# A change to a kernel

A Trainium2 kernel in Tile. Each change is traced through the code before it is run; then its result is given, and at the end why.

## The inputs

From the reference program:

~~~python
kernel_name = 'mk_flamingo_gated_d2_seqx_r4_57d6a2'
~~~

The reference program's inputs, by name, type and shape:

~~~text
x: float32 [8, 512, 512]
ctx_2048: float32 [8, 64, 512]
mask_BxS2_bk0: bool [8, 64]
g_xattn: float32 [2]
g_ffn: float32 [2]
L0_xattn_Wq: float32 [512, 512]
L0_xattn_Wg: float32 [512, 512]
L0_xattn_bg: float32 [512]
L0_xattn_Wkv: float32 [1024, 512]
L0_xattn_Wo: float32 [512, 512]
L0_ffn_proj1: float32 [2048, 512]
L0_ffn_proj1_bias: float32 [2048]
L0_ffn_proj2: float32 [512, 2048]
L0_ffn_proj2_bias: float32 [512]
L0_ffn_gate_w: float32 [512, 8]
L1_ffn_gate_weight: float32 [32, 512]
L1_ffn_gate_up_proj: float32 [32, 384, 512]
L1_ffn_down_proj: float32 [32, 512, 192]
L1_ffn_merge_groups: int32 [32]
L1_ffn_dominant_experts: int32 [8]
~~~

## The kernel

This version passes the check below. Parts that the changes do not touch are left out, as marked.

~~~python
import math
from contextlib import ExitStack
from types import SimpleNamespace
import concourse.bass as bass
import concourse.tile as tile
from concourse import mybir
from concourse._compat import with_exitstack
from concourse.bass import ds, ts
from concourse.masks import make_identity
F32 = mybir.dt.float32
I32 = mybir.dt.int32
U8 = mybir.dt.uint8
# ... lines 13 to 16 left out
PSUM = bass.MemoryType.PSUM
P = 128
B, S, D = 8, 512, 512
M = 64
NT = S // P
NC = D // P
HD = 32
DFF = 2048
NF = DFF // P
E, G, I = 32, 8, 192
NJ = G * I // P
# ... lines 28 to 30 left out
H2 = 256
class Ordered:
    def __init__(self, tc, name, on):
        self._tc, self._engine, self._name, self._on = tc, getattr(tc.nc, name), name, on
# ... lines 35 to 68 left out
):
    in_order = {"tensor", "vector", "scalar", "gpsimd", "sync"}
    nc = SimpleNamespace(**{e: Ordered(tc, e, in_order) for e in in_order})
    stack = ctx.enter_context
    const = stack(tc.tile_pool(name="const", bufs=1))
    work = stack(tc.tile_pool(name="work", bufs=2))
    small = stack(tc.tile_pool(name="small", bufs=2))
    dram = stack(tc.tile_pool(name="dram", bufs=1, space=bass.MemoryType.DRAM))
    phase = ExitStack()
    awork = phase.enter_context(tc.tile_pool(name="attention", bufs=1))
    first = ExitStack()
    start = first.enter_context(tc.tile_pool(name="start", bufs=1))
    ps = phase.enter_context(tc.tile_pool(name="ps", bufs=4, space=PSUM))
    kvp = first.enter_context(tc.tile_pool(name="kvp", bufs=2, space=PSUM))
    bank = {"ps": ps}
    def psum(name):
        return bank["ps"].tile([P, 512], F32, tag="ps", name=name)
    idle_banks = []
    def acc_bank(name):
        if not idle_banks:
            return bank["acc"].tile([P, 2, H2], F32, tag="acc", name=name), None
        n = idle_banks.pop(0)
        return bank["acc"].tile([P, 2, H2], F32, tag=f"acc{n}", name=name, bufs=1), n
    def temp(name):
        return work.tile([P, 512], F32, tag="t2", name=name, bufs=8)
# ... lines 94 to 97 left out
        return work.tile([P, 2, H2], F32, tag="ring", name=name, bufs=RING)
    xs = {}
    between = {
        (ph, b): dram.tile([P, NT, D], F32, tag=f"x_{ph}_{b}", name=f"x_{ph}_{b}")
        for ph in ("ff0", "ff1")
        for b in range(B)
    }
    def load_x(ph, b):
        if ph == "xa0" and b % 4 == 3:
            t = awork.tile([P, NT, D], F32, tag="x4", name=f"x_{ph}{b}")
        else:
            t = work.tile([P, NT, D], F32, tag="x", name=f"x_{ph}{b}", bufs=3)
        if ph == "xa0":
            src = x[ts(b, S), :].rearrange("(t p) d -> p t d", p=P)
        else:
            src = between[ph, b]
        queue = nc.scalar if ph == "xa0" and b > 1 else nc.sync
        queue.dma_start(out=t, in_=src)
        xs[ph, b] = t
    stores = []
    def flush():
        while stores:
            store_x(*stores.pop(0))
    def store_x(ph, b):
        t = xs.pop((ph, b))
        if ph == "ff1":
            for i in range(NT):
                nc.sync.dma_start(out=out[ds(b * S + i * P, P), :], in_=t[:, i, :])
        else:
            nc.scalar.dma_start(out=between[{"xa0": "ff0", "ff0": "ff1"}[ph], b], in_=t)
# ... lines 128 to 131 left out
    def load_kv(what, at):
        for c in range(NC):
            t = ring(f"w_{what}{c}").rearrange("p n f -> p (n f)")
            nc.sync.dma_start(out=t, in_=wkv[ts(c, P), at : at + D])
# ... lines 136 to 146 left out
    for _ in range(6):
# ... lines 148 to 167 left out
    GATE = {"xa0": gate_xa0, "ff0": gate_ff0, "ff1": gate_ff1}
    def work_out_gates():
        nc.vector.tensor_scalar(bg_half, bg_sb, 0.5, None, ALU.mult)
        nc.scalar.activation(gates, gates_in, AF.Tanh)
        nc.vector.tensor_scalar(gates_half, gates, 0.5, None, ALU.mult)
    def combining(eng, w):
        sub = ALU.subtract
        eng.tensor_tensor(w[5], w[3], w[1], sub)
        yield
        eng.tensor_tensor(w[1], w[1], w[0], sub)
        yield
        eng.tensor_tensor(w[4], w[3], w[1], sub)
        yield
        eng.tensor_tensor(w[6], w[2], w[4], sub)
        yield
    def combine(eng, w):
        for _ in combining(eng, w):
            pass
    def open_attention(name):
        t = awork.tile([P, 7, 2, H2], F32, tag=name, name=name)
        return [t[:, k] for k in range(7)]
    w_q, w_g, w_o = (open_attention(n) for n in ("w_q", "w_g", "w_o"))
    for half in range(2):
        for j in range(2):
            rows = wq.rearrange("(c p) f -> p c f", p=P)
            nc.sync.dma_start(out=w_q[2 * half + j], in_=rows[:, ts(half, 2), ts(j, H2)])
    raw_g = []
    for c in range(NC):
        raw_g.append(ring(f"raw_g{c}").rearrange("p n f -> p (n f)"))
        nc.sync.dma_start(out=raw_g[c], in_=wg[ts(c, P), :])
    rows = wo.rearrange("(c h e) f -> c h e f", c=NC, h=NC)
    for j in range(2):
        for h in range(NC):
            nc.sync.dma_start(out=w_o[2 * (h // 2) + j][:, h % 2, :], in_=rows[:, h, :, ts(j, H2)])
    load_x("xa0", 1)
    def order_gate():
        for c in range(NC):
            t = raw_g[c].rearrange("p (c h e) -> p h c e", c=NC, h=NC)
            for j in range(2):
                dst = w_g[2 * (c // 2) + j][:, c % 2, :].rearrange("p (h c e) -> p h c e", h=2, c=NC)
# ... lines 208 to 217 stand in the diff
        for i in range(n)
        for q in range(7)
    }
    picked = []
    def pick_experts():
        for g in range(G):
            picked.append(nc.sync.value_load(de_sb[0:1, g : g + 1], min_val=0, max_val=E - 1))
    def pieces(lo, hi, cut):
        at = lo
        while at < hi:
            end = min(hi, (at // I + 1) * I, (at // cut + 1) * cut)
            yield at // I, at, end
            at = end
    def raw_p1(t, i):
        src = p1.rearrange("(c p) f -> p c f", p=P)
        for half in range(2):
            for j in range(2):
                nc.sync.dma_start(
                    out=t[2 * half + j],
                    in_=src[:, ts(half, 2), DFF // 2 * j + H2 * i : DFF // 2 * j + H2 * (i + 1)],
                )
    def raw_p2(t, i):
        src = p2.rearrange("(c p) f -> p c f", p=P)
        for half in range(2):
            for j in range(2):
                c = NF // 2 * half + 2 * i
                nc.sync.dma_start(out=t[2 * half + j], in_=src[:, c : c + 2, ts(j, H2)])
    def raw_gu(t, i):
        for g, lo, hi in pieces(H2 * i, H2 * (i + 1), H2):
            for j in range(2):
                at = j * I + lo - g * I
                for half in range(2):
                    nc.sync.dma_start(
                        out=t[2 * half + j][:, :, lo - H2 * i : hi - H2 * i],
                        in_=gu[ds(picked[g], 1), ts(half, H2), at : at + hi - lo].rearrange(
# ... lines 253 to 255 left out
    def raw_dn(t, i):
        for g, lo, hi in pieces(512 * i, 512 * (i + 1), P):
            c = lo // P - 4 * i
            for j in range(2):
                nc.sync.dma_start(
                    out=t[2 * (c // 2) + j][lo % P : (hi - 1) % P + 1, c % 2, :],
                    in_=dn[ds(picked[g], 1), lo - g * I : hi - g * I, ts(j, H2)].rearrange(
                        "o i h -> (o i) h"
                    ),
                )
    def build_weights(ph, tile7):
        todo = {
            "ff0": (("up", raw_p1, 4), ("down", raw_p2, 4)),
            "ff1": (("up", raw_gu, 6),),
        }[ph]
        todo = [(kind, raw, i) for kind, raw, n in todo for i in range(n)]
        def load(kind, raw, i):
# ... lines 273 to 278 stand in the diff
            following = load(*todo[n + 1]) if n + 1 < len(todo) else None
            yield from combining(nc.gpsimd, t)
            for q in range(7):
# ... lines 282 to 309 stand in the diff
        mv = small.tile([P, NT, 2], F32, tag="mv", name=f"mv_{tag}")
        if ph == "xa0":
            in_order.add("vector")
        for t in range(NT):
            st = small.tile([P, 6], F32, tag="st", name=f"st_{tag}_{t}")
            nc.vector.bn_stats(st, xb[:, t, :])
            nc.vector.bn_aggr(mv[:, t, :], st)
        if b:
            in_order.discard("vector")
        var = small.tile([P, NT], F32, tag="var", name=f"var_{tag}")
        nc.vector.tensor_scalar(var, mv[:, :, 1], LN_EPS, None, ALU.add)
        rstd = small.tile([P, NT], F32, tag="rstd", name=f"rstd_{tag}")
        nc.gpsimd.tensor_tensor(rstd, var, neg_half, ALU.pow)
        if ph == "xa0" or tag.startswith("ff1") or tag == "ff0_0":
            yield
        if tag.startswith("ff1"):
            yield
        xn = {}
        def norm(t):
            xn[t] = work.tile([P, D], F32, tag="xn", name=f"xn_{tag}_{t}")
            nc.vector.tensor_scalar(
                xn[t], xb[:, t, :], mv[:, t, 0:1], rstd[:, t : t + 1], ALU.subtract, ALU.mult
            )
        def turn(t):
# ... lines 334 to 336 left out
            at = t % 2 * 2 + t // 2 if tag.startswith("ff1") else t
            nc.scalar.copy(xnT[:, :, ts(at, P)], pt)
# ... lines 339 to 353 left out
    turned = [dram.tile([P, NC, M], F32, tag=f"turned{b}", name=f"turned_{b}") for b in range(B)]
    shares = [dram.tile([G * NT, P], F32, tag=f"shares{b}", name=f"shares_{b}") for b in range(B)]
    blocks = {}
    kv = {}
    def keys_values():
        ctxT, k, v, banks = {}, {}, {}, {}
# ... lines 360 to 362 left out
        def transposed(pair):
# ... lines 364 to 366 left out
            ctxT[pair] = start.tile([P, NC, P], F32, tag="ctxT", name=f"ctxT_{pair}", bufs=4)
            nc.scalar.copy(ctxT[pair], pt)
        def projected(what, pair):
            p = banks[what, pair] = psum(f"p{what}_{pair}")
# ... lines 371 to 374 left out
        def taken(what, pair):
            p = banks.pop((what, pair))
            if what == "k":
                k[pair] = start.tile([P, D], F32, tag="k", name=f"k_{pair}", bufs=2)
                features(k[pair], p, f"k_{pair}")
            else:
                nc.scalar.copy(v[pair % 2][:, :, 0:P], p.rearrange("p (c q) -> p c q", q=P))
        def summed(pair):
            p = [kvp.tile([P, NC, H2], F32, tag="kv", name=f"pkv_{2 * pair + r}") for r in range(2)]
            banks["s", pair] = p
            for c in range(NC):
                for r in range(2):
                    rows = ts(r, M)
                    nc.tensor.matmul(
                        p[r][:, c, 0 : P + HD],
                        lhsT=k[pair][rows, ts(c, P)],
                        rhs=v[pair % 2][rows, c, :],
# ... lines 392 to 394 left out
        def kept(pair):
            for r, p in enumerate(banks.pop(("s", pair))):
                b = 2 * pair + r
                summary = awork.tile([P, NC, HD], F32, tag=f"summary{b}", name=f"summary_{b}")
                copy = nc.vector.tensor_copy if r else nc.scalar.copy
                for h in range(NC):
                    copy(summary[ts(h, HD)], p[ts(h, HD), :, ts(h, HD)])
                ksum = awork.tile([P, NC, HD], F32, tag=f"ksum{b}", name=f"ksum_{b}")
                nc.vector.tensor_tensor(
                    ksum, p[:, :, P : P + HD], heads.unsqueeze(1).to_broadcast([P, NC, HD]), ALU.mult
# ... lines 405 to 410 left out
    def features(dst, src, tag):
        shape = [P, *src.shape[1:]]
# ... lines 413 to 415 left out
        nc.scalar.activation(e, src, AF.Relu, scale=-1.0)
# ... lines 417 to 422 left out
    def token_combinations(ph, b, xnT):
        s = work.tile([P, 4, 2, H2], F32, tag="S", name=f"S_{ph}_{b}", bufs=1)
        a11, a12 = xnT[:, 0:2, 0:H2], xnT[:, 2:4, 0:H2]
        a21, a22 = xnT[:, 0:2, H2:S], xnT[:, 2:4, H2:S]
# ... lines 427 to 431 left out
    def prep_ff0(b):
        xnT = yield from normed("ff0", b, f"ff0_{b}")
        xb = xs["ff0", b]
# ... lines 435 to 438 left out
    def cross_attention(b):
        xb = xs["ff1", b]
        c2 = hpool.tile([P, D], F32, tag="ctx", name=f"ctxd_{b}", bufs=2)
# ... lines 442 to 452 left out
        ctxT = hpool.tile([P, NC, M], F32, tag="ctxdT", name=f"ctxdT_{b}", bufs=2)
# ... lines 454 to 550 left out
        for _ in range(4):
# ... lines 552 to 563 left out
    def spread_share(b, i):
        t = hpool.tile([P, 2, S], F32, tag="share", name=f"share_{b}_{i}", bufs=3)
        rows = shares[b].rearrange("(g t) q -> g (t q)", t=NT)
# ... lines 567 to 573 left out
    ORDER = (1, 2, 6, 5, 7, 4, 3)
    SLOT = {1: 0, 2: 2, 3: 3, 4: 6, 5: 1, 6: 4, 7: 5}
    BANK = {1: "x", 6: "x", 7: "x", 4: "x", 5: "w", 3: "w", 2: "z"}
    OPENS, CLOSES = (1, 5, 2), (4, 3, 2)
    class Unit:
        banks: dict
        order, head = ORDER, 5
# ... lines 581 to 592 left out
    class Up(Unit):
        kind = "up"
        def __init__(self, ph, b, i):
            self.ph, self.b, self.i, self.tag = ph, b, i, f"{ph}_{b}_{i}"
            self.banks, self.numbers, self.s = {}, {}, {}
# ... lines 598 to 617 left out
        def after(self, m, p):
# ... lines 619 to 624 left out
            if m == 6:
                held = "scalar" in in_order
                in_order.add("scalar")
                for _ in self.first:
                    pass
                if not held:
                    in_order.discard("scalar")
            if m == 7:
                self.rest(self.part(2, 2, self.banks["w"], self.s[7]))
            if m == 4:
                self.rest(self.part(2, 1, p, None))
            if m == 3:
                self.rest(self.part(1, 2, p, self.s[6]))
        def rest(self, part):
            for _ in part:
                pass
    inner = {}
    def combine_inner(at, prefix=""):
        a11, a12, a21, a22, s1, s2 = (inner[prefix + k][:, at, :] for k in INNER)
        nc.vector.tensor_tensor(s1, a21, a22, ALU.add)
        nc.vector.tensor_tensor(s2, s1, a11, ALU.subtract)
        nc.vector.tensor_tensor(a21, a11, a21, ALU.subtract)
    INNER = ("a11", "a12", "a21", "a22", "s1", "s2")
    def open_inner(ph, b, n):
        for k in INNER:
            inner[k] = hpool.tile([P, n, H2], F32, tag=k, name=f"{k}_{ph}_{b}")
    class Ff0Up(Up):
        def part(self, r, c, p, s):
            if (r, c) == (1, 1) and self.i == 0:
                open_inner("ff0", self.b, NF // 2)
            h = inner[f"a{r}{c}"][:, ts(self.i, 2), :]
            if s is not None:
                nc.vector.tensor_tensor(h, p, s, ALU.add)
                p = h
            yield
            for n in range(2):
                f = NF // 2 * (c - 1) + 2 * self.i + n
                nc.scalar.activation(h[:, n, :], p[:, n, :], AF.Gelu, bias=b1_sb[:, f : f + 1])
            if (r, c) == (1, 2):
                combine_inner(ts(self.i, 2))
    FF1_UNITS = (1, 0, 3, 2, 5, 4)
    class Ff1Up(Up):
        def part(self, r, c, p, s):
            if (r, c) == (1, 1):
                if self.i == FF1_UNITS[0]:
                    open_inner("ff1", self.b, NJ // 2)
                self.g = {}
            if c == 1:
                g = halves(temp(f"g{r}_{self.tag}"))
                th = halves(temp(f"th{r}_{self.tag}"))
                if s is not None:
                    nc.vector.tensor_tensor(g, p, s, ALU.add)
                    p = g
                yield
                nc.scalar.activation(th, p, AF.Tanh, scale=0.5)
                nc.vector.scalar_tensor_tensor(g, th, 1.0, p, ALU.add, ALU.mult)
                share = spread_of[self.b, self.i][:, :, ts(r - 1, H2)]
                nc.vector.tensor_tensor(g, g, share, ALU.mult)
                self.g[r] = g
                if r == 2:
                    h = inner["a2" + "12"[self.i % 2]][:, ts(self.i // 2, 2), :]
                    nc.vector.tensor_tensor(h, self.up22, g, ALU.mult)
            else:
                h = inner[f"a{r}" + "12"[self.i % 2]][:, ts(self.i // 2, 2), :]
                u = halves(temp(f"up{r}_{self.tag}"))
                nc.vector.tensor_tensor(u, p, s, ALU.add)
                if r == 2:
                    self.up22 = u
                else:
                    nc.vector.tensor_tensor(h, u, self.g[1], ALU.mult)
                    if self.i % 2 == 0:
                        combine_inner(ts(self.i // 2, 2))
    class Down(Unit):
        kind, i, prefix = "down", 0, ""
        def __init__(self, ph, b, chunks):
            self.ph, self.b, self.chunks, self.tag, self.banks = ph, b, chunks, f"{ph}_{b}_down", {}
            self.numbers = {}
        def product(self, m, p):
            names = {1: "a11", 2: "a12", 4: "a22", 5: "s1", 6: "s2", 7: "a21", 3: "s2"}
            if m == 1:
                self.inner = {k: inner[self.prefix + k] for k in INNER}
            a = self.inner[names[m]]
            w = self.weights(m)
            for k in range(self.chunks):
                for t in range(2):
                    nc.tensor.matmul(
                        p[:, t, :],
                        lhsT=a[:, k, ts(t, P)],
                        rhs=w[k // 2][:, k % 2, :],
                        **self.mark(m, 2 * k + t),
                    )
        def after(self, m, p):
            xb = xs[self.ph, self.b]
            parts = {1: (1, 1), 2: (1, 1), 6: (1, 2), 7: (2, 2), 4: (2, 1), 3: (1, 2)}
            todo = [(parts[m], p)] if m in parts else []
            if m == 7:
                todo.append(((2, 2), self.banks["w"]))
            for (r, c), src in todo:
                dst = xb[:, ts(r - 1, 2), ts(c - 1, H2)]
                nc.vector.scalar_tensor_tensor(dst, src, GATE[self.ph], dst, ALU.mult, ALU.add)
            if m == 6:
                s2, a12 = self.inner["s2"], self.inner["a12"]
                nc.vector.tensor_tensor(s2, a12, s2, ALU.subtract)
# ... lines 728 to 740 stand in the diff
            if m in self.OPENS:
                two = [acc_bank(f"{name}{k}_{self.tag}") for k in range(2)]
                self.banks[name] = [t.rearrange("p n (h q) -> p (n h) q", q=P) for t, _ in two]
                self.numbers[name] = [n for _, n in two]
            self.product(m, self.banks[name])
# ... lines 746 to 821 stand in the diff
            super().__init__("xa0", b, 0)
            self.tag = f"q{b}"
            self.q = aunits.tile([P, NC, S], F32, tag="q", name=f"q_{b}", bufs=2)
        def weights(self, m):
            return (w_q[SLOT[m]],)
        def part(self, r, c, p, s):
            t = halves(temp(f"qs{r}{c}_{self.tag}"))
            if s is not None:
                nc.vector.tensor_tensor(t, p, s, ALU.add)
            else:
                nc.scalar.copy(t, p)
            p = t
            yield
            features(self.q[:, ts(c - 1, 2), ts(r - 1, H2)], p, f"{r}{c}_{self.tag}")
    class GUp(Up):
        def __init__(self, b):
            super().__init__("xa0", b, 1)
            self.tag = f"g{b}"
            self.th = aunits.tile([P, NC, S], F32, tag="th", name=f"th_{b}")
        def weights(self, m):
            return (w_g[SLOT[m]],)
        def part(self, r, c, p, s):
            dst = self.th[:, ts(c - 1, 2), ts(r - 1, H2)]
            if s is not None:
                nc.vector.tensor_tensor(dst, p, s, ALU.add)
                p = dst
            yield
            for n in range(2):
                f = 2 * (c - 1) + n
                nc.scalar.activation(dst[:, n, :], p[:, n, :], AF.Tanh, bias=bg_half[:, f : f + 1], scale=0.5)
    over = {}
    def denominators(b, q):
        pd = psum(f"pd_{b}")
        for c in range(NC):
            nc.tensor.matmul(pd[ts(c, HD), :], lhsT=kv[b][1][:, c, :], rhs=q[:, c, :], start=True, stop=True)
            in_order.add("tensor")
        in_order.discard("tensor")
        z = temp(f"z_{b}")
        nc.vector.tensor_scalar(z, pd, ATT_EPS, None, ALU.add)
        yield
        for r in range(2):
            nc.vector.reciprocal(z[:, ts(r, H2)], z[:, ts(r, H2)])
            yield
        over[b] = dram.tile([P, S], F32, tag=f"over{b}", name=f"over_{b}")
        nc.sync.dma_start(out=over[b], in_=z)
        yield
    def spread(b):
        rows = over[b].rearrange("(c h k) t -> c k h t", c=NC, k=8)
        over[b] = aunits.tile([P, NC, S], F32, tag="over", name=f"spread_{b}")
        for c in range(NC):
            nc.sync.dma_start(out=over[b][ts(c, HD)], in_=rows[c, 0].partition_broadcast(HD))
    def gated(b, th, half):
        for h in (2 * half, 2 * half + 1):
            nc.vector.scalar_tensor_tensor(
                th[:, h, :], th[:, h, :], 1.0, over[b][:, h, :], ALU.add, ALU.mult
            )
    def numerators(b, q):
        summary = kv[b][0]
        pn = [psum(f"pn{h}_{b}") for h in range(NC)]
        in_order.add("tensor")
        for c in range(NC):
            for h in range(NC):
                rows = ts(h, HD)
                nc.tensor.matmul(
                    pn[h][ts(c, HD), :], lhsT=summary[rows, c, :], rhs=q[rows, c, :], start=True, stop=True
                )
        return pn
    def attended(b, th, pn):
        if b < B - 1:
            a = aunits.tile([P, 2, 2, 2, H2], F32, tag="a", name=f"a_{b}")
# ... lines 892 to 895 left out
        for h in range(NC):
            nc.vector.tensor_tensor(
                a[:, :, h // 2, h % 2, :], halves(th[:, h, :]), halves(pn[h]), ALU.mult
            )
        for k in ("s1", "s2"):
            inner["x" + k] = aunits.tile([P, 2, H2], F32, tag=k, name=f"{k}_xa0_{b}")
        for r in range(2):
            for c in range(2):
                inner[f"xa{r + 1}{c + 1}"] = a[:, r, c]
        combine_inner(slice(0, 2), "x")
    class ODown(Down):
        def __init__(self, b):
            super().__init__("xa0", b, 2)
            self.prefix = "x"
# ... lines 910 to 912 left out
    def steps(units, late=late):
        for u in units:
            for n, m in enumerate(u.order[: u.head]):
                yield u, m
                if n == 0:
                    yield from late
                    late.clear()
            late.extend((u, k) for k in u.order[u.head :])
    work_list = (
        [("xa0", b, prep_xa0(b)) for b in range(B)]
        + [("ff0", b, prep_ff0(b)) for b in range(B)]
        + [("ff1", b, prep_ff1(b)) for b in range(B)]
# ... lines 925 to 950 left out
    next(prep)
# ... lines 952 to 955 left out
    next(prep)
    kept(0)
    next(prep)
    next(prep)
# ... lines 960 to 963 left out
    combine(nc.vector, w_q)
# ... lines 965 to 972 left out
    next(prep)
    summed(3)
    kept(3)
    for _ in prep:
        pass
    set_aside()
    first.close()
    bank["acc"] = phase.enter_context(tc.tile_pool(name="acc", bufs=4, space=PSUM, reuse_waits="tile"))
    aunits = phase.enter_context(tc.tile_pool(name="attention_units", bufs=1, reuse_waits="tile"))
    in_order -= {"tensor", "vector", "scalar"}
    builder = build_weights("ff0", lambda name: [ring(f"raw_{name}_{q}") for q in range(7)])
    done = None
    ticks = iter(range(10**6))
    def tick():
        if next(ticks) % 3 == 2:
            next(builder, None)
    for b in range(B):
        prep = work_list[b + 1][2]
        if b == B // 2 + 1:
            nc.vector.tensor_scalar(b2_sb, b2_sb, gate_ff0, None, ALU.mult)
        q = QUp(b)
        for n, (u, m) in enumerate(steps([q])):
            u.step(m)
            if done and n in (1, 3):
                gated(done[0], done[2], n // 2)
            if b == B - 1 and n == 1:
                load_x("ff0", 0)
# ... lines 1000 to 1002 left out
        if done:
            attended(done[0], done[2], numerators(*done[0:2]))
        g = GUp(b)
        den = denominators(b, q.q)
        for n, (u, m) in enumerate(steps([g])):
# ... lines 1008 to 1010 left out
            if n == 1:
                if b + 2 < B:
                    load_x("xa0", b + 2)
                elif b + 1 == B:
                    load_x("ff0", 1)
            if b == B - 1 and n > 3:
                next(den, None)
            if n == 3 or n > 3 and not done:
                some(prep)
        if not done:
            for _ in den:
                pass
            spread(b)
        if b == B - 1:
            for _ in den:
                pass
            spread(b)
            pn = numerators(b, q.q)
        for n, (u, m) in enumerate(steps([ODown(done[0])] if done else [])):
            u.step(m)
            in_order.discard("tensor")
            if b < B - 1:
                next(den, None)
                if n == 6:
                    spread(b)
            elif n in (1, 2):
                gated(b, g.th, n - 1)
            elif n == 4:
                attended(b, g.th, pn)
            if n in ((0, 1, 3, 5) if b < B - 1 else (4, 5, 6)):
                some(prep)
            tick()
        for _ in prep:
            pass
        done = b, q.q, g.th
    for _ in builder:
# ... lines 1047 to 1054 stand in the diff
    for n in range(B, 3 * B):
        plan += [(u, m, n) for u, m in steps(units_of(*work_list[n][0:2]), later)]
    plan += [(u, m, 3 * B - 1) for u, m in later]
    ring_w = {}
# ... lines 1059 to 1070 stand in the diff
                continue
            key = (u.ph, u.kind, u.b, u.i, m)
            ring_w[key] = []
            for i in [u.i] if u.kind == "up" else range(u.chunks // 2):
                t = ring(f"w_{u.ph}_{u.kind}_{u.b}_{i}_{m}")
# ... lines 1076 to 1085 stand in the diff
    for _ in range(RING):
        next(loads)
    for u, m in [*steps([ODown(B - 1)]), *late]:
        u.step(m)
    late.clear()
    flush()
    phase.close()
    bank.update(
        ps=stack(tc.tile_pool(name="ff_ps", bufs=3, space=PSUM, reuse_waits="tile")),
        acc=stack(tc.tile_pool(name="ff_acc", bufs=1, space=PSUM, reuse_waits="tile")),
    )
    idle_banks += range(5)
    hpool = stack(tc.tile_pool(name="inner", bufs=1, reuse_waits="tile"))
    router_sb = hpool.tile([P, NC, E], F32, tag="router_w", name="router_sb")
    nc.gpsimd.dma_start(out=router_sb, in_=router.rearrange("(c p) e -> p c e", p=P))
    of_group = hpool.tile([P, G, E], F32, tag="of_group", name="of_group")
    mg_i = hpool.tile([P, E], I32, tag="mg_i", name="mg_i")
    nc.gpsimd.dma_start(out=mg_i, in_=mg.rearrange("e o -> o e").partition_broadcast(P))
    mg_f = hpool.tile([P, E], F32, tag="mg_f", name="mg_f")
    def groups():
        nc.vector.tensor_copy(mg_f, mg_i)
        for g in range(G):
# ... lines 1108 to 1124 stand in the diff
    for u, m, n in plan:
        if n != at:
            if n == 2 * B:
                in_order.clear()
            if at is not None and n < 3 * B:
                for _ in work_list[n][2]:
# ... lines 1131 to 1138 stand in the diff
        for _ in range(tiles_of(u, m)):
            next(loads, None)
# ... lines 1141 to 1159 stand in the diff
        if n == B + 2 and k == 10:
            groups()
        if k == 20 and n + 2 < 3 * B:
            load_x(*work_list[n + 2][0:2])
        prep = work_list[n + 1][2]
        if held:
            if u.kind == "down" and u.b == work_list[n][1] and m == u.order[ahead]:
                for _ in prep:
                    pass
            continue
        ahead = 1 if n < 2 * B else 3
        until = sum(p == n for _, _, p in plan) - 7 + ahead
        count = steps_of(*work_list[n + 1])
        if k * count // until > (k - 1) * count // until:
            held = next(prep, None) == "last"
    while pending:
        pending.pop(0)()
    flush()
def kernel(**inputs):
    import numpy as np
    import concourse.bacc as bacc
    from concourse.bass_utils import run_bass_kernel_spmd
    a = {k: np.asarray(v) for k, v in inputs.items()}
    laid_out = {
# ... lines 1184 to 1194 left out
        "b1": a["L0_ffn_proj1_bias"].reshape(NF, P).T,
# ... lines 1196 to 1205 left out
    for name, v in laid_out.items():
        v = np.ascontiguousarray(v)
        arrays[f"in_{name}"] = v
        args.append(
            nc.dram_tensor(f"in_{name}", v.shape, U8 if v.dtype == bool else mybir.dt.from_np(v.dtype), kind="ExternalInput").ap()
        )
    args.append(nc.dram_tensor("out", (B * S, D), F32, kind="ExternalOutput").ap())
# ... lines 1213 to 1216 left out
~~~

## The check

Each version is built for the chip and then run in the instruction-level simulator with its race detector on. The run must end, and the outputs must be finite and agree with the reference within bounds. A version can fail by a data race, a semaphore race, a deadlock, NaN or inf, wrong values, a read of memory that it has not written, or a refusal by the build. The simulator fills memory that was never written with NaN and refuses most reads of bytes that still belong to an earlier tile. Tile gives a tile its slot at its first write; tiles of one tag take their slots in the order in which the code first writes them, while other ready work may be reordered; a deadlock over slots is found when the kernel is built.

## Change 1, to the kernel above

~~~diff
--- before.py
+++ after.py
@@ -208,10 +208,16 @@
                 nc.scalar.copy(dst, t[:, ts(j, 2)])
         combine(nc.gpsimd, w_g)
         combine(nc.gpsimd, w_o)
-    SPLIT_ORDER = (2, 4, 1, 6, 5, 7, 3)
+    SPLIT_ORDER = {"ff0": (1, 4, 2, 6, 5, 7, 3), "ff1": (2, 4, 1, 6, 5, 7, 3)}
+    SPLIT_CHUNKS = {"ff0": NF // 4, "ff1": NJ // 4}
     SPLIT_INNER = (1, 2, 4, 5, 6, 7, 3)
-    SPLIT_CHUNKS = NJ // 4
-    stream = dram.tile([P, 7, 7, SPLIT_CHUNKS, P], F32, tag="stream", name="stream")
+    SPLIT_SLOT = {1: 0, 6: 1, 2: 2, 3: 3, 4: 4, 5: 5, 7: 6}
+    ONCE = 2
+    stream = {
+        ph: dram.tile([P, 7, 7, n, P], F32, tag=f"stream_{ph}", name=f"stream_{ph}")
+        for ph, n in SPLIT_CHUNKS.items()
+    }
+    streamed = set()
     store = {
         (ph, kind, i, q): dram.tile([P, 2, H2], F32, tag=f"{ph}_{kind}{i}_{q}", name=f"{ph}_{kind}{i}_{q}")
         for ph, kind, n in (("ff0", "up", 4), ("ff0", "down", 4), ("ff1", "up", 6))
@@ -273,6 +279,15 @@
             t = tile7(f"{ph}_{kind}{i}")
             raw(t, i)
             return t
+        if ph == "ff1":
+            for kind, raw, i in todo:
+                t = load(kind, raw, i)
+                yield
+                yield from in_twos(combining(nc.gpsimd, t))
+                for q in range(7):
+                    nc.sync.dma_start(out=store[ph, kind, i, q], in_=t[q])
+                yield
+            return
         t = load(*todo[0])
         yield
         for n, (kind, raw, i) in enumerate(todo):
@@ -282,28 +297,38 @@
                 nc.sync.dma_start(out=store[ph, kind, i, q], in_=t[q])
             yield
             t = following
-        if ph == "ff1":
-            yield from build_stream(tile7)
-    def build_stream(tile7):
-        place = [SPLIT_ORDER.index(m) for m in (1, 5, 2, 3, 6, 7, 4)]
-        for i in range(SPLIT_CHUNKS):
-            t = tile7(f"ff1_down{i}")
-            w = [t[k] for k in place]
-            raw_dn(w, i)
-            yield
-            yield from combining(nc.gpsimd, w)
-            t = buildp_view(t)
-            more = buildp_view(tile7(f"ff1_split{i}"))
-            m = {
-                1: t[:, :, 0, 0], 5: t[:, :, 0, 1], 2: t[:, :, 1, 0], 3: t[:, :, 1, 1],
-                6: more[:, :, 0, 0], 7: more[:, :, 0, 1], 4: more[:, :, 1, 0],
-            }
-            for dst, a, b in ((7, 3, 5), (5, 5, 1), (6, 3, 5), (4, 2, 6)):
-                nc.gpsimd.tensor_tensor(m[dst], m[a], m[b], ALU.subtract)
+    def in_twos(steps):
+        for n, _ in enumerate(steps):
+            if n % 2:
                 yield
-            for n, k in enumerate(SPLIT_INNER):
-                nc.sync.dma_start(out=stream[:, :, n, i, :], in_=m[k])
-            yield
+    def build_stream(ph, raw, tile7):
+        place = [SPLIT_ORDER[ph].index(m) for m in (1, 5, 2, 3, 6, 7, 4)]
+        for i in range(SPLIT_CHUNKS[ph]):
+            t = tile7(f"{ph}_down{i}")
+            w = [t[:, k] for k in place]
+            raw(w, i)
+            yield
+            yield from in_twos(combining(nc.gpsimd, w))
+            b = t.rearrange("p k n (h q) -> p k n h q", q=P)
+            b11, b12, b21, b22 = (b[:, :, n, h] for n in range(2) for h in range(2))
+            def keep(m, w):
+                nc.sync.dma_start(out=stream[ph][:, :, SPLIT_INNER.index(m), i, :], in_=w)
+            sub = ALU.subtract
+            for m, w in ((1, b11), (2, b21), (3, b22)):
+                keep(m, w)
+            yield
+            nc.gpsimd.tensor_tensor(b12, b12, b11, sub)
+            keep(5, b12)
+            yield
+            nc.gpsimd.tensor_tensor(b22, b22, b12, sub)
+            keep(6, b22)
+            yield
+            nc.gpsimd.tensor_tensor(b21, b21, b22, sub)
+            nc.gpsimd.tensor_tensor(b11, b22, b11, sub)
+            keep(4, b21)
+            keep(7, b11)
+            yield
+        streamed.add(ph)
     def normed(ph, b, tag):
         xb = xs[ph, b]
         xnT = work.tile([P, NC, S], F32, tag="xnT", name=f"xnT_{tag}")
@@ -728,13 +753,13 @@
             if m == 3:
                 stores.append((self.ph, self.b))
     class SplitDown(Unit):
-        kind, i = "down", 0
-        order, head = SPLIT_ORDER, 6
+        kind, i, head = "down", 0, 6
         BANK = {2: "z", 4: "v", 1: "x", 6: "x", 7: "x", 5: "w", 3: "w"}
         OPENS, CLOSES = (2, 4, 1, 5), (2, 4, 7, 3)
         NAMES = {1: "a11", 2: "a12", 4: "a22", 5: "s1", 6: "s2", 7: "a21", 3: "s2"}
-        def __init__(self, ph, b, chunks):
-            self.ph, self.b, self.chunks, self.tag, self.banks = ph, b, chunks, f"{ph}_{b}_down", {}
+        def __init__(self, ph, b):
+            self.ph, self.b, self.tag, self.banks = ph, b, f"{ph}_{b}_down", {}
+            self.chunks, self.order = SPLIT_CHUNKS[ph], SPLIT_ORDER[ph]
             self.combined, self.numbers = {}, {}
         def step(self, m):
             name = self.BANK[m]
@@ -746,76 +771,110 @@
             self.after(m, self.banks[name])
             if m in self.CLOSES:
                 idle_banks.extend(self.numbers[name])
+            n = self.order.index(m) + 1
+            if n < 7:
+                self.combine(self.order[n])
         def quarters(self, m):
             a = inner[self.NAMES[m]].rearrange("p (k n) (t q) -> p t n k q", n=2, q=P)
-            return {f"{t + 1}{n + 1}": a[:, t, n] for t in range(2) for n in range(2)}
+            return [a[:, t, n] for t in range(2) for n in range(2)]
         def combine(self, m):
-            a = self.quarters(m)
-            s = second.tile([P, 4, self.chunks, P], F32, tag="split", name=f"split{m}_{self.tag}", bufs=2)
-            nc.vector.tensor_tensor(s[:, 0], a["21"], a["22"], ALU.add)
-            nc.vector.tensor_tensor(s[:, 1], s[:, 0], a["11"], ALU.subtract)
-            nc.vector.tensor_tensor(s[:, 2], a["11"], a["21"], ALU.subtract)
-            nc.vector.tensor_tensor(s[:, 3], a["12"], s[:, 1], ALU.subtract)
+            a11, a12, a21, a22 = self.quarters(m)
+            s = [
+                splits.tile([P, self.chunks, P], F32, tag="split", name=f"split{m}{k}_{self.tag}", bufs=7)
+                for k in range(4)
+            ]
+            nc.vector.tensor_tensor(s[0], a21, a22, ALU.add)
+            nc.vector.tensor_tensor(s[1], s[0], a11, ALU.subtract)
+            nc.vector.tensor_tensor(s[2], a11, a21, ALU.subtract)
+            nc.vector.tensor_tensor(s[3], a12, s[1], ALU.subtract)
             self.combined[m] = s
         def product(self, m, p):
-            a, s = self.quarters(m), self.combined.pop(m)
+            (a11, a12, _, a22), s = self.quarters(m), self.combined.pop(m)
             w = ring_w[self.ph, self.kind, self.b]
-            operand = {1: a["11"], 2: a["12"], 4: a["22"], 5: s[:, 0], 6: s[:, 1], 7: s[:, 2], 3: s[:, 3]}
+            operand = {1: a11, 2: a12, 4: a22, 5: s[0], 6: s[1], 7: s[2], 3: s[3]}
+            opened = set() if m in self.OPENS else {0, 1}
             for n, k in enumerate(SPLIT_INNER):
                 for c in range(self.chunks):
-                    at = (SPLIT_ORDER.index(m) * 7 + n) * self.chunks + c
+                    at = (self.order.index(m) * 7 + n) * self.chunks + c
+                    bank, place = divmod(SPLIT_SLOT[k], 4)
                     nc.tensor.matmul(
-                        p[n // 4][:, n % 4, :],
+                        p[bank][:, place, :],
                         lhsT=operand[k][:, c, :],
                         rhs=w[at // 4][:, ts(at % 4, P)],
-                        start=m in self.OPENS and n % 4 == 0 and c == 0,
+                        start=bank not in opened,
                         stop=True,
                         skip_group_check=True,
                     )
+                    opened.add(bank)
+        def joined(self, m):
+            def onto(k, by):
+                return lambda: nc.vector.tensor_tensor(m(k), m(k), m(by), ALU.add)
+            rows = slice(SPLIT_SLOT[2], SPLIT_SLOT[3] + 1), slice(SPLIT_SLOT[4], SPLIT_SLOT[5] + 1)
+            first = m(slice(SPLIT_SLOT[1], SPLIT_SLOT[6] + 1))
+            ops = [onto(6, 1), onto(7, 6), onto(6, 5)]
+            ops.append(lambda: nc.vector.tensor_tensor(m(rows[0]), m(rows[0]), first, ALU.add))
+            return [*ops, onto(4, 7), onto(5, 7)], [m(r) for r in rows]
+        def gated(self, dst, src):
+            nc.vector.scalar_tensor_tensor(dst, src, GATE[self.ph], dst, ALU.mult, ALU.add)
+        def at_once(self, m, p, parts):
+            t = [temp(f"part{m}{k}_{self.tag}").rearrange("p (s q) -> p s q", q=P) for k in range(2)]
+            nc.scalar.copy(t[0], p[0])
+            nc.scalar.copy(t[1][:, 0:3], p[1][:, 0:3])
+            def places(k):
+                if isinstance(k, slice):
+                    return t[k.start // 4][:, k.start % 4 : k.start % 4 + 2].rearrange("p s q -> p (s q)")
+                return t[SPLIT_SLOT[k] // 4][:, SPLIT_SLOT[k] % 4]
+            ops, rows = self.joined(places)
+            for op in ops:
+                op()
+            xb = xs[self.ph, self.b]
+            for r, c in parts:
+                for n in range(2):
+                    self.gated(xb[:, 2 * (r - 1) + n, ts(c - 1, H2)], rows[n])
         def after(self, m, p):
-            if m == SPLIT_ORDER[0]:
-                t = second.tile([P, 7, 4, P], F32, tag="sums", name=f"sums_{self.tag}")
-                self.sums = {(r + 1, c + 1): t[:, :, 2 * r + c, :] for r in range(2) for c in range(2)}
-                self.all_sums = t
+            if m == 6:
+                nc.vector.tensor_tensor(inner["s2"], inner["a12"], inner["s2"], ALU.subtract)
+            if self.ph == "ff0":
+                parts = {1: [(1, 1)], 2: [(1, 1)], 4: [(2, 1)], 6: [(1, 2)], 3: [(1, 2)], 5: [(2, 2)]}
+                self.at_once(m, p, parts.get(m, [(2, 2), (2, 1)]))
+                if m == 3:
+                    stores.append((self.ph, self.b))
+                return
+            if m == self.order[0]:
+                self.sums = second.tile([P, 4, 7, P], F32, tag="sums", name=f"sums_{self.tag}")
             def first(part):
-                nc.scalar.copy(self.sums[part][:, 0:4], p[0])
-                nc.scalar.copy(self.sums[part][:, 4:7], p[1][:, 0:3])
+                nc.scalar.copy(self.sums[:, part, 0:4], p[0])
+                nc.scalar.copy(self.sums[:, part, 4:7], p[1][:, 0:3])
             def more(part):
                 for at, src in ((slice(0, 4), p[0]), (slice(4, 7), p[1][:, 0:3])):
-                    dst = self.sums[part][:, at]
+                    dst = self.sums[:, part, at]
                     nc.vector.tensor_tensor(dst, src, dst, ALU.add)
             if m in (2, 4, 6, 5):
-                first({2: (1, 1), 4: (2, 1), 6: (1, 2), 5: (2, 2)}[m])
+                first({2: 0, 4: 2, 6: 1, 5: 3}[m])
             if m == 7:
-                more((2, 2))
-                more((2, 1))
+                more(3)
+                more(2)
             if m in (1, 3):
-                more({1: (1, 1), 3: (1, 2)}[m])
-            if m == 6:
-                nc.vector.tensor_tensor(inner["s2"], inner["a12"], inner["s2"], ALU.subtract)
+                more({1: 0, 3: 1}[m])
             last = self.b == B - 1
             if m == 3:
-                pending.extend(self.whole(0, 1) if last else self.whole(None, None))
+                pending.extend(self.whole(m, slice(1, 2) if last else slice(0, 4)))
             if m == 1 and last:
-                pending.extend(self.whole(0, 0))
+                pending.extend(self.whole(m, slice(0, 1)))
             if m == 7 and last:
-                pending.extend(self.whole(1, None))
-        def whole(self, r, c):
-            x5 = xs[self.ph, self.b].rearrange("p (t r) (c h q) -> p t h (r c) q", t=2, c=2, q=P)
-            at = slice(0, 4) if r is None else ts(r, 2) if c is None else ds(2 * r + c, 1)
-            m = {k: self.all_sums[:, n, at] for n, k in enumerate(SPLIT_INNER)}
-            def onto(k, by):
-                return lambda: nc.vector.tensor_tensor(m[k], m[k], m[by], ALU.add)
-            def out_of(k, t, h):
-                dst = x5[:, t, h, at]
-                return lambda: nc.vector.scalar_tensor_tensor(dst, m[k], GATE[self.ph], dst, ALU.mult, ALU.add)
-            def done():
-                if (r, c) in ((None, None), (0, 1)):
-                    stores.append((self.ph, self.b))
-            return [
-                onto(6, 1), out_of(1, 0, 0), out_of(2, 0, 0), onto(5, 6), out_of(5, 0, 1), out_of(3, 0, 1),
-                out_of(5, 1, 1), out_of(7, 1, 1), onto(7, 6), out_of(7, 1, 0), out_of(4, 1, 0), done,
-            ]
+                pending.extend(self.whole(m, slice(2, 4)))
+        def whole(self, m, at):
+            def places(k):
+                if isinstance(k, slice):
+                    return self.sums[:, at, k].rearrange("p a s q -> p a (s q)")
+                return self.sums[:, at, SPLIT_SLOT[k]]
+            ops, rows = self.joined(places)
+            x4 = xs[self.ph, self.b].rearrange("p (t r) (c y) -> p t (r c) y", t=2, c=2)
+            for n in range(2):
+                ops.append(lambda n=n: self.gated(x4[:, n, at], rows[n]))
+            if m == 3:
+                ops.append(lambda: stores.append((self.ph, self.b)))
+            return ops
     class QUp(Up):
         ph, i = "xa0", 0
         def __init__(self, b):
@@ -1047,8 +1106,8 @@
         pass
     def units_of(ph, b):
         if ph == "ff0":
-            return [Ff0Up(ph, b, i) for i in range(4)] + [Down(ph, b, NF // 2)]
-        return [Ff1Up(ph, b, i) for i in FF1_UNITS] + [SplitDown(ph, b, NJ // 4)]
+            return [Ff0Up(ph, b, i) for i in range(4)] + [Down(ph, b, NF // 2) if b < ONCE else SplitDown(ph, b)]
+        return [Ff1Up(ph, b, i) for i in FF1_UNITS] + [SplitDown(ph, b)]
     pending = []
     later = []
     plan = []
@@ -1059,12 +1118,13 @@
     def load_steps():
         for u, m, _ in plan:
             if isinstance(u, SplitDown):
-                flat = stream.rearrange("p a b c q -> p (a b c q)")
+                assert u.ph in streamed
+                flat = stream[u.ph].rearrange("p a b c q -> p (a b c q)")
                 w = ring_w.setdefault((u.ph, u.kind, u.b), [])
-                while 4 * len(w) < (SPLIT_ORDER.index(m) + 1) * 7 * SPLIT_CHUNKS:
+                while 4 * len(w) < (u.order.index(m) + 1) * 7 * u.chunks:
                     at = 4 * P * len(w)
                     t = ring(f"w_{u.ph}_{u.kind}_{u.b}_{len(w)}").rearrange("p n f -> p (n f)")
-                    n = min(4 * P, 49 * SPLIT_CHUNKS * P - at)
+                    n = min(4 * P, 49 * u.chunks * P - at)
                     nc.sync.dma_start(out=t[:, 0:n], in_=flat[:, at : at + n])
                     w.append(t)
                     yield
@@ -1076,10 +1136,10 @@
                 nc.sync.dma_start(out=t, in_=store[u.ph, u.kind, i, SLOT[m]])
                 ring_w[key].append(t)
                 yield
-    down_of = {u.b: u for u, _, _ in plan if isinstance(u, SplitDown)}
+    down_of = {(u.ph, u.b): u for u, _, _ in plan if isinstance(u, SplitDown)}
     def tiles_of(u, m):
         if isinstance(u, SplitDown):
-            n, of = SPLIT_ORDER.index(m), 7 * SPLIT_CHUNKS
+            n, of = u.order.index(m), 7 * u.chunks
             return -(-of * 7 // 4) - of * 6 // 4 if n == 6 else of * (n + 1) // 4 - of * n // 4
         return 1 if u.kind == "up" else u.chunks // 2
     loads = load_steps()
@@ -1108,17 +1168,20 @@
             nc.vector.tensor_scalar(of_group[:, g, :], mg_f, float(g), None, ALU.is_equal)
     in_order &= {"sync"}
     build = ExitStack()
-    buildp = build.enter_context(tc.tile_pool(name="build", bufs=2, reuse_waits="tile"))
-    seven = {}
-    def build_tiles(name):
-        t = buildp.tile([P, 7, 2, H2], F32, tag="build", name=f"build_{name}")
-        parts = [t[:, q] for q in range(7)]
-        seven[id(parts[0])] = t
-        return parts
-    def buildp_view(parts):
-        return seven[id(parts[0])].rearrange("p k n (h q) -> p k n h q", q=P)
+    splits = stack(tc.tile_pool(name="splits", bufs=1, reuse_waits="tile"))
+    buildp = build.enter_context(tc.tile_pool(name="build", bufs=1, reuse_waits="tile"))
+    def build_tile(name):
+        return buildp.tile([P, 7, 2, H2], F32, tag="build", name=f"build_{name}")
     pick_experts()
-    builder = build_weights("ff1", build_tiles)
+    again = build_stream("ff0", raw_p2, build_tile)
+    def build_second():
+        def seven(name):
+            t = build_tile(name)
+            return [t[:, q] for q in range(7)]
+        yield from build_weights("ff1", seven)
+        yield from build_stream("ff1", raw_dn, build_tile)
+    builder = build_second()
+    ticks = 0
     def steps_of(ph, b, _):
         return 5 if ph == "ff0" else 24
     at, held = None, False
@@ -1131,8 +1194,7 @@
                     pass
             at, k, held = n, 0, False
         if n == 2 * B and k == 0:
-            for _ in builder:
-                pass
+            assert next(builder, None) is None and "ff1" in streamed
             build.close()
             second = stack(tc.tile_pool(name="second", bufs=1, reuse_waits="tile"))
         u.step(m)
@@ -1141,19 +1203,19 @@
         for _ in range(4):
             if pending:
                 pending.pop(0)()
-        if isinstance(u, Ff1Up) and u.i == FF1_UNITS[-1]:
-            if m in (2, 7):
-                down_of[u.b].combine({2: 2, 7: 4}[m])
-            if m == 3:
-                down_of[u.b].combine(1)
-        if isinstance(u, SplitDown) and m in (4, 1, 6, 5, 7):
-            u.combine(SPLIT_ORDER[SPLIT_ORDER.index(m) + 1])
+        if isinstance(u, Ff1Up) and u.i == FF1_UNITS[-1] and m == 2:
+            down_of["ff1", u.b].combine(2)
+        if isinstance(u, Ff0Up) and u.i == 3 and m == 7 and u.b >= ONCE:
+            down_of["ff0", u.b].combine(1)
         k += 1
         if k == 6:
             flush()
         if u.kind == "up" and u.ph == "ff1" and m == 5 and u.i < 4:
             spread_share(u.b, FF1_UNITS[FF1_UNITS.index(u.i) + 2])
-        if k % 4 == 0:
+        ticks += 1
+        if ticks % 2 == 0 and "ff0" not in streamed:
+            next(again, None)
+        elif ticks % 4 == 0:
             next(builder, None)
         if n + 1 == 3 * B:
             continue
~~~

### Trace

1. Hunks in order.
 - `SPLIT_ORDER`, `SPLIT_CHUNKS` and `stream` become per-phase dicts (chunks: ff0 4, ff1 3). `SPLIT_SLOT` (PSUM place per inner product), `ONCE` and `streamed` are new.
 - `build_weights` gets a serial ff1 branch. `build_stream(ph, raw, tile7)` works in place in one build tile.
 - `SplitDown`: per-instance `order` and `chunks`; `combine` makes four `splits` tiles (tag "split", bufs=7) and is called from `step`; `product` places by `SPLIT_SLOT`; `joined`, `at_once` and `whole` rebuild the sums.
 - `units_of` uses `SplitDown` for ff0 when b >= 2. `load_steps`, `down_of` and `tiles_of` follow the phase.
 - Pools: `splits` added, `build` bufs 2→1, split tiles moved out of `second`. `again`, `builder` and `ticks` are paced anew.

2. Weight algebra, outer level. `place` follows (1,5,2,3,6,7,4), which is `SLOT` inverted, so w[0..6] carry products 1,5,2,3,6,7,4. `raw_p2` fills w[0..3] with B11, B12, B21, B22, and `combining` leaves w[1]=B12-B11, w[4]=B22-w[1], w[5]=B22-B12, w[6]=B21-w[4]. Tile index k is therefore the position in `SPLIT_ORDER[ph]`, which is what `at = (self.order.index(m) * 7 + n) * self.chunks + c` reads.

3. Inner level, in place: `b12-=b11` (m5), `b22-=b12` (T2, m6), `b21-=b22` (m4), `b11=b22-b11`. The last is T2-B11 = B22-B12, the required m7. Are originals destroyed before they are kept? `keep` for 1, 2 and 3 is traced before any of these subtractions, so the overwrite is a WAR dependency that Tile tracks. All seven entries of `SPLIT_INNER` get a `keep`, so no stream part is unwritten.

4. Is K split alike on both sides? `raw_p2` takes chunks `NF // 2 * half + 2 * i` and the next one, so n is parity and i the chunk. `quarters` uses "(k n)" with n=2 on an inner tile of 8 chunks, giving k=4 = `SPLIT_CHUNKS["ff0"]`. They agree.

5. PSUM places. Slots 0..3 (products 1,6,2,3) are bank 0 and slots 4..6 (4,5,7) are bank 1. In `SPLIT_INNER` order k=1 is first in bank 0 and k=4 first in bank 1; each gets start once. By the Trainium skill's PSUM page, start clears the written bits of the whole bank, and later matmuls without it overwrite where clear and add where set. So places 6, 2, 3 and 5, 7 overwrite on their first chunk and accumulate afterwards. For m in 6, 7, 3 `opened = {0, 1}`, so everything accumulates onto x or w as meant.

6. Joining. `onto(6,1)` gives U2; `onto(7,6)` gives U3; `onto(6,5)` gives U2+M5. Slots 2:4 plus slots 0:2 give M2+M1=C11 and M3+U2+M5=C12. Then M4+U3=C21 and M5+U3=C22 sit in slots 4 and 5. The removed code's sums are the same: its (1,1) received U2+M5 and M7. Each row pair is adjacent, hence [P,256].

7. Outer parts in ff0: x after 1 is M1 → C11; v → C21; z → C11; x after 6 → C12; w after 5 → C22; x after 7 → C22 and C21; w after 3 → C12. `parts.get(m, ...)` defaults only for 7. Destination tile `2 * (r - 1) + n` fits ff0, whose `normed` uses `at = t`. ff1 permutes with `t % 2 * 2 + t // 2`, and `whole` uses "(t r)" with index (r c), matching sums 0..3. Correct in both.

8. Does `combine` read finished inner tiles? ff0: `combine(1)` after Up 3's m=7 reads a11, completed at m=6. `combine(4)` after step 1 reads a22, finished at m=7. The late 4 and 3 of Up 3 then run, before step 4 and `combine(2)` (a12), followed by s2, s1, a21. ff1: unit 5 writes a12 and a22, and its late steps run after unit 4's m=1, before `combine(2)` at m=2. `combine(4)` follows step 2; a11 ends at unit 4's late m=3, before step 4 and `combine(1)`. After 6, s2 is rewritten, and `combine(3)` comes only after step 7. The late m=3 looks up the global `inner` after the next Up's m=1. The lines that begin part (1,1) are left out, but it needs product 2's sum and so cannot start by m=1.

9. Split slots: eight tiles for two combines against seven buffers. The eighth waits for the previous s[0], read by a product already traced. The wait points backwards, so no slot cycle.

10. PSUM banks: five numbered. Up 3 holds x and w (2), SplitDown x adds 2 → 4. After the late steps: x 2, v 2 closed, z 2 closed, w 2 → 4. Late m=3: w 2 plus the next Up's x → 3. A `None` number never enters `idle_banks`.

11. Pacing. `again` yields 7 per chunk (1+2+4), 28 in all, and ends on the 29th call, tick 58, which is b=1's step 23. The first ff0 SplitDown load is ring tile 141 (56+56+28+1). By tick 58 the loads are RING + 56 + 23. The assert `u.ph in streamed` would need RING ≥ 62 to fail. RING's line is left out, but 62 tiles are 124 KiB, and with x 24, xnT 16, S 8, t2 16 and six inner tiles 48 the total passes the 208 KiB usable. It holds.

12. `builder` yields 6*4 + 3*7 = 45 and needs 46 calls, at ticks 60, 64, … 240. The ff0 steps before n == 2B number 279, so "ff1" is in `streamed` at the assert. The ff1 up stores end near tick 152, before their prefetch in n=15.

13. Ring counts: ff0 196 blocks are 49 tiles, 7 per m; `tiles_of` gives 7 each, and for n=6 49-42=7. Is RING at least 7? The earlier builder held seven ring tiles plus the next seven, so yes.

14. Prep pacing with one late step: at steady b the total is 35, `until` 29, order[1] at k=31. At b=2 the total is 36, `until` 30, order[1] at 32. `held` is set before it is needed, and Up 3's late reads of S are already traced.

15. Space: old build 2×14336 = 28672 bytes. New splits 7×2048 = 14336 plus build 14336 = 28672. Later splits 14336 plus sums 4*7*128*4 = 14336 = 28672, the same region. Nothing grows.

16. `at_once`: ScalarE reads PSUM into `temp` tiles and VectorE works on SBUF starting at partition 0. Slot 7 of t[1] is never written and never read: slices are 0:2, 2:4, 4:6 and the single slot 6. GpSimd touches only SBUF. The build tile's next raw load waits for its earlier `keep` DMAs, which precede it on sync, so bufs=1 makes no cycle.

17. Weighing: no fault found. The riskiest new access is the ff0 stream load ahead of its build. It is closed by tick 58 against tile 141, with `streamed.add(ph)` set after every `keep`. What remains is unseen lines and the fp32 error of a second Winograd level in ff0, already used in ff1. The forecast is a pass.

Verdict before the run: it passes the check (chance of passing: 86 in 100).

### Result

The version passed the check. It also gave the right result on a Trainium2 chip.

## Why change 1 passed

A near version deadlocked:

~~~text
DeadlockException: Deadlock detected!
Tile ctxd_2_10094 (needed by I-10095, InstDMACopy from kernel.py::468) is waiting for a slot of tag 'ctx' of pool 'inner' (bufs=2); all of that tag's slots are held by ctxd_0_8174, ctxd_1_9119.
Tile ctxdT_2_10104 (needed by I-10105, InstDMACopy from kernel.py::479) is waiting for a slot of tag 'ctxdT' of pool 'inner' (bufs=2); all of that tag's slots are held by ctxdT_0_8184, ctxdT_1_9129.
Tile build_ff1_up0_3838 (needed by I-3844, InstDMACopy from kernel.py::40) is waiting for a slot of tag 'build' of pool 'build' (bufs=1); all of that tag's slots are held by build_ff1_up0_3836.
[cut]
~~~

From that version to this one:

~~~diff
--- before.py
+++ after.py
@@ -859,10 +859,10 @@
             last = self.b == B - 1
             if m == 3:
-                pending.extend(self.whole(ds(1, 1) if last else slice(0, 4)))
+                pending.extend(self.whole(m, slice(1, 2) if last else slice(0, 4)))
             if m == 1 and last:
-                pending.extend(self.whole(ds(0, 1)))
+                pending.extend(self.whole(m, slice(0, 1)))
             if m == 7 and last:
-                pending.extend(self.whole(slice(2, 4)))
-        def whole(self, at):
+                pending.extend(self.whole(m, slice(2, 4)))
+        def whole(self, m, at):
             def places(k):
                 if isinstance(k, slice):
@@ -873,5 +873,5 @@
             for n in range(2):
                 ops.append(lambda n=n: self.gated(x4[:, n, at], rows[n]))
-            if at != ds(0, 1) and at != slice(2, 4):
+            if m == 3:
                 ops.append(lambda: stores.append((self.ph, self.b)))
             return ops
@@ -1176,5 +1176,8 @@
     again = build_stream("ff0", raw_p2, build_tile)
     def build_second():
-        yield from build_weights("ff1", lambda name: [build_tile(name)[:, q] for q in range(7)])
+        def seven(name):
+            t = build_tile(name)
+            return [t[:, q] for q in range(7)]
+        yield from build_weights("ff1", seven)
         yield from build_stream("ff1", raw_dn, build_tile)
     builder = build_second()
~~~

The easiest place to break is the single build slot: `buildp` has `bufs=1`, and `build_tile` always uses tag "build". `build_weights` needs several weight parts alive together, because `combining` reads and writes across `w[0]` to `w[6]`. The passing code makes one tile per unit, `t = build_tile(name)`, and returns seven views, `[t[:, q] for q in range(7)]`. All seven share one slot, and the next unit's tile waits only for work traced before it.

The near version called `build_tile(name)[:, q]` inside the comprehension, so each unit made seven separate tiles for that slot. `raw_gu` first writes `t[0]`, then `t[2]`. The message shows build_ff1_up0_3838 waiting while build_ff1_up0_3836 holds the slot. By their numbers these are likely `t[0]` and `t[2]`. The holder is released only after `combining` and its store DMA, which need the tiles that cannot get a slot.

The deciding rule, from the code and the message: tiles of one tag share `bufs` slots, and a slot frees only after its tile's last access. The waits on ctxd_2 and ctxdT_2 are likely consequences. `build_stream` was never exposed, since it takes one tile: `t = tile7(...)`.

The trace in hindsight. The forecast was right. Step 16 came nearest, with "bufs=1 makes no cycle", but it argued only the handover from one build tile to the next and did not quote the `seven` helper.
Step 11, "b=1's step 23", holds for b=1's own products; two late steps of b=0's down run among them, so in the plan's count for b=1 tick 58 is the 25th step.
Step 11, "ring tile 141": two late Up loads follow the first split step, so it is 139.
Step 11, "RING ≥ 62": RING + 79 reaches 139 at 60; its space argument still holds.
Step 15, "Nothing grows": the ff1 pools went from 12288 + 14336 = 26624 to 28672 bytes; the peak stays 28672.
Steps 8, 11 and 13 leaned on left-out lines; the pass settles slots, space and values for this version.

To carry over. When a builder helper changes from several tiles to views of one, or a pool drops to `bufs=1`, count how many `tile()` calls one unit makes and whether all must be alive at once.
